# A change to a kernel

A Trainium2 kernel in raw Bass. Each change is traced through the code before it is run; then its result is given, and at the end why.

## The inputs

From the reference program:

~~~python
kernel_name = 'mk_sandwich_d4_jaxref_r8_2a1848'
~~~

The reference program's inputs, by name, type and shape:

~~~text
L0_attn_x: float32 [16, 256, 128]
L0_attn_v_first: float32 [8, 64, 128]
L0_attn_ln_pre_w: float32 [128]
L0_attn_ln_pre_b: float32 [128]
L0_attn_ln_attn_w: float32 [128]
L0_attn_ln_attn_b: float32 [128]
L0_attn_ln_ffn_w: float32 [128]
L0_attn_ln_ffn_b: float32 [128]
L0_attn_x_r: float32 [128]
L0_attn_x_w: float32 [128]
L0_attn_x_k: float32 [128]
L0_attn_x_v: float32 [128]
L0_attn_x_a: float32 [128]
L0_attn_x_g: float32 [128]
L0_attn_w0: float32 [128]
L0_attn_w1: float32 [128, 64]
L0_attn_w2: float32 [64, 128]
L0_attn_a0: float32 [128]
L0_attn_a1: float32 [128, 64]
L0_attn_a2: float32 [64, 128]
L0_attn_g1: float32 [128, 128]
L0_attn_g2: float32 [128, 128]
L0_attn_k_k: float32 [128]
L0_attn_k_a: float32 [128]
L0_attn_r_k: float32 [16, 8]
L0_attn_W_r: float32 [128, 128]
L0_attn_W_k: float32 [128, 128]
L0_attn_W_v: float32 [128, 128]
L0_attn_W_o: float32 [128, 128]
L0_attn_gn_w: float32 [128]
L0_attn_gn_b: float32 [128]
L0_attn_ffn_x_k: float32 [128]
L0_attn_W_ffn1: float32 [128, 512]
L0_attn_W_ffn2: float32 [512, 128]
L0_ffn_shared_w1: float32 [512, 128]
L0_ffn_shared_b1: float32 [512]
L0_ffn_shared_w2: float32 [128, 512]
L0_ffn_shared_b2: float32 [128]
L0_ffn_router_w: float32 [8, 128]
L0_ffn_router_b: float32 [8]
L0_ffn_spec_w1: float32 [8, 512, 128]
L0_ffn_spec_b1: float32 [8, 512]
L0_ffn_spec_w2: float32 [8, 128, 512]
L0_ffn_spec_b2: float32 [8, 128]
L1_attn_Wqkvg: float32 [512, 128]
L1_attn_bqkvg: float32 [512]
L1_attn_wave_frequency: float32 [16]
L1_attn_wave_damping: float32 [16]
L1_attn_wave_phase: float32 [16]
L1_attn_field_coupling: float32 [16, 16]
L1_attn_Wout: float32 [128, 128]
L1_attn_bout: float32 [128]
L1_ffn_wqkv: float32 [2, 128, 1536]
L1_ffn_q_scale: float32 [2, 64]
L1_ffn_k_scale: float32 [2, 64]
L1_ffn_wo: float32 [2, 512, 128]
L1_ffn_ln_g: float32 [2, 128]
L1_ffn_ln_b: float32 [2, 128]
L1_ffn_w1: float32 [2, 128, 682]
L1_ffn_b1: float32 [2, 682]
L1_ffn_w2: float32 [2, 341, 128]
L1_ffn_b2: float32 [2, 128]
L2_attn_W_in: float32 [128, 2320]
L2_attn_conv_w: float32 [256, 4]
L2_attn_conv_b: float32 [256]
L2_attn_delta_param: float32 [16]
L2_attn_W_gate: float32 [128, 256]
L2_attn_norm_w: float32 [256]
L2_attn_W_out: float32 [256, 128]
L2_ffn_gate_w: float32 [8, 128]
L2_ffn_w1: float32 [512, 8, 128]
L2_ffn_b1: float32 [8, 512]
L2_ffn_w2: float32 [128, 8, 512]
L2_ffn_b2: float32 [8, 128]
L3_attn_norm_scale: float32 [128]
L3_attn_w_in: float32 [128, 644]
L3_attn_conv_weight: float32 [4, 256]
L3_attn_conv_bias: float32 [256]
L3_attn_A_log: float32 [4]
L3_attn_dt_bias: float32 [4]
L3_attn_w_out: float32 [256, 128]
L3_ffn_ln1_weight: float32 [128]
L3_ffn_ln1_bias: float32 [128]
L3_ffn_ln2_weight: float32 [128]
L3_ffn_ln2_bias: float32 [128]
L3_ffn_qkv_weight: float32 [192, 128]
L3_ffn_proj_weight: float32 [128, 128]
L3_ffn_router_weight: float32 [128, 8]
L3_ffn_moe_w1: float32 [8, 128, 256]
L3_ffn_moe_w2: float32 [8, 256, 128]
~~~

## The kernel

This version passes the check below. Parts that the changes do not touch are left out, as marked.

~~~python
from contextlib import ExitStack
import numpy as np
import concourse.bass as bass
from concourse import mybir
F32 = mybir.dt.float32
BF16 = mybir.dt.bfloat16
ALU = mybir.AluOpType
ACT = mybir.ActivationFunctionType
AX = mybir.AxisListType
SEQS, SEQ, C = 16, 256, 128
P = 128
TILES = SEQS * SEQ // P
PAIRS = SEQS // 2
PT = 4
PN = PT * P
# ... lines 16 to 32 left out
        self.bank = [ctx.enter_context(nc.psum_tensor(f"bank{i}", [P, 512], F32)) for i in range(8)]
# ... lines 34 to 36 left out
    def sb(self, name, shape, dtype=F32, ctx=None):
        return (ctx or self.ctx).enter_context(self.nc.sbuf_tensor(name, shape, dtype))
    def sem(self, name):
        handle = self.nc.alloc_semaphore(name)
        self.semaphores.append(handle)
        return handle
# ... lines 43 to 46 left out
class Norm:
    def __init__(self, core, name, rows, eps, buffers):
        self.core, self.rows, self.eps = core, rows, eps
# ... lines 50 to 71 left out
    def power_shifted(self, pool, turn):
        pool.wait_ge(self.moments_ready, turn + 1)
        pool.tensor_tensor(self.rstd[:], self.shifted[:], self.core.minus_half[:, 0:self.rows],
                           ALU.pow).then_inc(self.rstd_ready, 1)
# ... lines 76 to 96 left out
    def __init__(self, core, name, keep_rows, turned, last=False, bank=7):
        self.core, self.keep_rows, self.turned, self.last = core, keep_rows, turned, last
# ... lines 99 to 113 left out
        core = self.core
# ... lines 115 to 117 left out
        last = dve.tensor_tensor(x, x, core.branch[:], ALU.add)
# ... lines 119 to 127 left out
        core = self.core
# ... lines 129 to 135 left out
    def pool(self, pool, i):
        self.of_branch.power(pool, i)
        if self.last:
            return
        self.of_x.power(pool, i)
        if self.keep_rows:
            pool.wait_ge(self.fresh_ready, i + 1)
            pool.tensor_copy(self.core.normed[:, bass.ds(i * PT, PT), :],
                             self.core.fresh[:]).then_inc(self.fresh_kept, 1)
# ... lines 145 to 154 left out
EXPERTS = 8
def top_two(core, name, ctx, logits, weights, normalised, act_exp):
    shape = [P, TILES, EXPERTS]
# ... lines 158 to 163 left out
    def wide(small):
# ... lines 165 to 204 left out
def moe_block(core, name, tail, shared, bias, normalised, chunks, capacity=None, source_t=None, base=None):
# ... lines 206 to 210 left out
    with ExitStack() as ctx:
        w1 = core.sb(f"{name}_w1", [P, heads, hidden], ctx=ctx)
# ... lines 213 to 232 left out
        weights_in, router_in = core.sem(f"{name}_weights_in"), core.sem(f"{name}_router_in")
# ... lines 234 to 256 left out
        def _(sp):
# ... lines 258 to 260 left out
            sp.dma_start(w1[:], dram[f"{name}_w1"]).then_inc(weights_in, 16)
# ... lines 262 to 269 left out
        def _(pe):
# ... lines 271 to 284 left out
            def pair(i, has_tail):
                def up(e):
# ... lines 287 to 424 left out
def sorted_moe(core, name, tail, parts, shared, normalised):
# ... lines 426 to 435 left out
    ALL_UNITS, MOST = ALL_GROUPS * GROUP, GROUP * max(groups_of)
    PE_OF = len(parts) * EXPERTS
# ... lines 438 to 445 left out
    with ExitStack() as ctx:
        sb = lambda n, shape, dtype=F32: core.sb(f"{name}_{n}", shape, dtype, ctx=ctx)
        sem = lambda n: core.sem(f"{name}_{n}")
# ... lines 449 to 454 left out
        picked, before = sb("picked", every), sb("before", every)
# ... lines 456 to 462 left out
        wide, by_unit = sb("wide", [P, PE_OF, MOST]), sb("by_unit", [1, ALL_UNITS, EXPERTS])
# ... lines 464 to 512 left out
        def _(sp):
# ... lines 514 to 560 left out
            for p in PARTS:
                low, high = first_group[p], first_group[p + 1] - 1
                if low == 0:
                    group(p, 0)
                    low = 1
# ... lines 566 to 570 left out
        def _(pe):
# ... lines 572 to 619 left out
            def up(g, k):
# ... lines 621 to 770 left out
        def _(dve):
# ... lines 772 to 809 left out
            for p in PARTS:
                low, high = first_pair[p] * PT, first_pair[p + 1] * PT
# ... lines 812 to 881 left out
            def mix(i):
# ... lines 883 to 931 left out
class TurnedNorm:
    def __init__(self, core, name, ctx, bank, eps=None):
        self.core, self.bank = core, bank
        self.norm = Norm(core, name, PT, core.eps if eps is None else eps, core.norm_buffers(name, PT, ctx))
        self.rows = core.sb(f"{name}_rows", [P, PT, C], ctx=ctx)
        self.rows_ready, self.turned = core.sem(f"{name}_rows_ready"), core.sem(f"{name}_turned")
# ... lines 938 to 941 left out
    def dve_rows(self, dve, i, row_of):
        dve.wait_ge(self.turned, i)
        self.norm.apply(dve, i, lambda r: self.rows[:, r, :], row_of).then_inc(self.rows_ready, 1)
    def pool(self, pool, i):
        self.norm.power(pool, i)
    def pe(self, pe, i):
# ... lines 948 to 951 left out
        last.then_inc(self.turned, 1)
    def act(self, act, i, out, scale, shift):
        act.wait_ge(self.turned, i + 1)
        return act.activation(out, self.bank[:], ACT.Identity, bias=shift, scale=scale).then_inc(self.taken, 1)
def attention_over_sequences(core):
    nc, dram = core.nc, core.dram
    HEADS, GROUPS, HD = 16, 4, 8
# ... lines 959 to 962 left out
    with ExitStack() as ctx:
        qkv = core.sb("attn_qkv", [P, TILES, GROUPS * GW], ctx=ctx)
        scores = core.sb("attn_scores", [P, LAGS, TILES * HEADS], ctx=ctx)
        mixed = core.sb("attn_mixed", [P, TILES, C], ctx=ctx)
# ... lines 967 to 969 left out
        cols = core.sb("attn_cols", [P, 4], ctx=ctx)
# ... lines 971 to 973 left out
        weights_in = core.sem("attn_weights_in")
        with ExitStack() as inner:
# ... lines 976 to 979 left out
            def _(sp):
                sp.dma_start(cols[:], dram["attn_cols"]).then_inc(weights_in, 16)
# ... lines 982 to 1028 left out
        with ExitStack() as inner:
# ... lines 1030 to 1081 left out
            def _(pe):
# ... lines 1083 to 1098 left out
                for lag in range(LAGS):
                    pe.wait_ge(pool_values, lag + 1)
                    pe.wait_ge(dve_values, lag + 1)
                    for b in range(PAIRS - 1, lag // 2 - 1, -1):
                        if lag == 0 and b == 0:
                            pe.wait_ge(share_ready, 1)
                        low = max(PT * b, 2 * lag)
# ... lines 1106 to 1111 left out
            def _(dve):
# ... lines 1113 to 1135 left out
                for lag in range(LAGS):
                    dve.tensor_tensor(of_lag(lag), of_lag(lag), top[:, first_of(lag):],
                                      ALU.subtract).then_inc(shifted, 1)
# ... lines 1139 to 1212 left out
def ssm_block(core, tail):
    nc, dram = core.nc, core.dram
    name = "ssm"
    HEADS, INNER, STATE, TAPS, CH = 16, 2 * C, 64, 4, 2
# ... lines 1217 to 1219 left out
    ROWS = 2 * HEADS
# ... lines 1221 to 1227 left out
    with ExitStack() as ctx:
        sb = lambda n, shape, dtype=F32: core.sb(f"{name}_{n}", shape, dtype, ctx=ctx)
        sem = lambda n: core.sem(f"{name}_{n}")
        wx, wdt = sb("wx", [P, INNER]), sb("wdt", [P, 2, ROWS])
        wbc, wgate, wout = sb("wbc", [P, 2 * EACH, P]), sb("wgate", [P, INNER]), sb("wout", [P, CH, C])
        taps, cols, head_cols = sb("taps", [P, CH, TAPS + 1]), sb("cols", [P, CH]), sb("head_cols", [P, 1])
        future = sb("future", [P, P], BF16)
        padded, conv = sb("padded", [P, CH, 2, SEQ + TAPS - 1]), sb("conv", [P, CH, PN])
# ... lines 1236 to 1245 left out
        raw, bent, magnitude, delta, logs, cum = (space[:, n * PN:(n + 1) * PN] for n in range(6))
        weights_in, zeroed, folded = sem("weights_in"), sem("zeroed"), sem("folded")
# ... lines 1248 to 1251 left out
        padded_ready, conv_ready, bend_ready, x_bent = (sem("padded_ready"), sem("conv_ready"), sem("bend_ready"),
# ... lines 1253 to 1369 left out
        def _(pe):
# ... lines 1371 to 1410 left out
            def two_units(n):
# ... lines 1412 to 1417 left out
                for part, (rows, width) in enumerate(((s[0], SEQ), (s[1], P))):
                    for b in range(2):
                        if part == 0:
                            wait_from(pe, mixer_done, n + b - SCORES + 1)
                        low = slice(b * STATE, (b + 1) * STATE)
# ... lines 1423 to 1472 left out
        def _(act):
            def take(i, kind, n):
                if kind == "x":
# ... lines 1476 to 1478 left out
                    act.activation(padded[:, n, :, TAPS - 1:], bank[:].rearrange("p (j t) -> p j t", j=2),
                                   ACT.Identity).then_inc(padded_ready, 1)
# ... lines 1481 to 1553 left out
        def _(dve):
            def convolve(i, steps):
                for k in steps:
                    for c in range(CH):
                        if k == 0:
                            dve.wait_ge(padded_ready, i * CH + c + 1)
# ... lines 1560 to 1604 left out
            def blend(n):
                dve.wait_ge(decay_done, n + 1)
                dve.wait_ge(scores_up, n + 1)
                if n % EACH == 0:
                    wait_from(dve, y_up, n // EACH - 1)
                dve.tensor_tensor(mixer[:, n % (2 * EACH), :], decay[:, n // QUAD % RING, n % QUAD, :], gbank[n % SCORES][:, 0:SPAN],
                                  ALU.mult).then_inc(mixer_done, 1)
# ... lines 1612 to 1660 left out
def mamba_block(core, tail):
    nc, dram = core.nc, core.dram
    name = "mamba"
    HEADS, INNER, STATE, TAPS, CH = 4, 2 * C, 64, 4, 2
    HD = INNER // HEADS
    SPAN = 3 * P
    ROWS = PAIRS * HEADS
# ... lines 1668 to 1671 left out
    with ExitStack() as ctx:
        sb = lambda n, shape, dtype=F32: core.sb(f"{name}_{n}", shape, dtype, ctx=ctx)
        sem = lambda n: core.sem(f"{name}_{n}")
        wx, wdt = sb("wx", [P, INNER]), sb("wdt", [P, PAIRS, ROWS])
        wbc, wgate, wout = sb("wbc", [P, 2 * STATE]), sb("wgate", [P, INNER]), sb("wout", [P, CH, C])
        taps, cols, head_cols = sb("taps", [P, CH, TAPS + 1]), sb("cols", [P, CH]), sb("head_cols", [ROWS, 2])
# ... lines 1678 to 1681 left out
        raw, bent, delta, logs, cum = (sb(n, [ROWS, PN]) for n in ("raw", "bent", "delta", "logs", "cum"))
        ones_dt = sb("ones_dt", [ROWS, SEQ])
        starts, dt_rows = sb("starts", [P, PT, ROWS]), sb("dt_rows", [P, PT, ROWS])
        padded, conv = sb("padded", [P, CH, 2, SEQ + TAPS - 1]), sb("conv", [P, CH, 2, SEQ])
# ... lines 1686 to 1689 left out
        weights_in, zeroed = sem("weights_in"), sem("zeroed")
# ... lines 1691 to 1697 left out
        padded_ready, conv_ready, x_bent = sem("padded_ready"), sem("conv_ready"), sem("x_bent")
        bc_ready, gate_ready, x_rows_ready = sem("bc_ready"), sem("gate_ready"), sem("x_rows_ready")
        masked, decay_done = sem("masked"), sem("decay_done")
        scores_up, mixer_done, mixed = sem("scores_up"), sem("mixer_done"), sem("mixed")
# ... lines 1702 to 1786 left out
        def _(pe):
# ... lines 1788 to 1799 left out
            def item(i, kind, n, steps=range(TAPS)):
# ... lines 1801 to 1809 left out
                elif kind == "conv":
                    pe.wait_ge(padded_ready, i * CH + CH)
# ... lines 1812 to 1841 left out
            def mix(q):
# ... lines 1843 to 1855 left out
                last.then_inc(mixed, 1)
# ... lines 1857 to 1902 left out
        def _(act):
            def take_in(i):
                act.wait_ge(in_turned, i + 1)
                act.activation(core.normed_t[:, of_pair(i)], (gbank[1], ybank[0])[i % 2][:], ACT.Identity,
                               scale=cols[:, 0:1]).then_inc(in_ready, 1)
            def take_x(i):
# ... lines 1909 to 1911 left out
                for c in range(CH):
                    bank = wait_up(act, i, "x", c)
                    act.activation(padded[:, c, :, TAPS - 1:], bank[:].rearrange("p (j t) -> p j t", j=2),
                                   ACT.Identity).then_inc(padded_ready, 1)
# ... lines 1916 to 1985 left out
        def _(dve):
# ... lines 1987 to 2001 left out
            def convolve(i, steps):
                if 0 in steps:
                    wait_from(dve, work_up, turn_of[i - 1, "turn_x", 0] + 1 if i > 0 else 0)
                    dve.wait_ge(padded_ready, i * CH + 1)
# ... lines 2006 to 2014 left out
            def take_rows(i):
                wait_from(dve, mixed, (i - 1) * 2 * CH)
                for c in range(CH):
# ... lines 2018 to 2020 left out
                    dve.tensor_tensor(by_head(x_rows[:, i % 2, :, c * P:(c + 1) * P]),
                                      by_head(bank[:].rearrange("p (t k) -> p t k", t=PT)),
                                      rates.broadcast_to([P, PT, 2, HD]), ALU.mult).then_inc(x_rows_ready, 1)
            def take_gated(i, j):
                dve.wait_ge(mixed, (i * 2 + j + 1) * CH)
# ... lines 2026 to 2048 left out
            def blend(n):
                i, u = divmod(n, UNITS)
                j = u // HEADS
                dve.wait_ge(decay_done, n + 1)
                dve.wait_ge(scores_up, i * 2 + j + 1)
                wait_from(dve, mixed, n // 2 - MIXED // 2 + 1)
                dve.tensor_tensor(mixer[:, n % MIXED, :], decay[:, n // HEADS % RING, n % HEADS, :], gbank[j][:, 0:SPAN],
                                  ALU.mult).then_inc(mixer_done, 1)
# ... lines 2057 to 2075 left out
            dve.tensor_tensor(delta[:], delta[:], bent[:], ALU.add).then_inc(delta_ready, 1)
# ... lines 2077 to 2135 left out
def local_layers(core, tail):
    nc, dram = core.nc, core.dram
    name = "local"
    LAYERS = 2
    STEPS = LAYERS * PAIRS
    HEADS, HD = 8, 64
# ... lines 2142 to 2144 left out
    FC = -(-HID // P)
# ... lines 2146 to 2180 left out
        return sum(len(items_at(items, before)) for before in range(step))
    def number(kind, step):
        items = bank1_items if kind in bank1_items else bank0_items
# ... lines 2184 to 2190 left out
    with ExitStack() as ctx:
        sb = lambda n, shape, dtype=F32: core.sb(f"{name}_{n}", shape, dtype, ctx=ctx)
        sem = lambda n: core.sem(f"{name}_{n}")
        wqkv, wo = sb("wqkv", [P, LAYERS, 3 * INNER]), sb("wo", [P, LAYERS, CH, C])
        w1, w2 = sb("w1", [P, LAYERS, FC, 2, P]), sb("w2", [P, LAYERS, FC, C])
        cols = sb("cols", [P, LAYERS, 3 + 2 * FC])
# ... lines 2197 to 2214 left out
        weights_in, tables_ready = sem("weights_in"), sem("tables_ready")
# ... lines 2216 to 2251 left out
        def _(sp):
# ... lines 2253 to 2271 left out
            for s in range(2 * STEPS):
                if live(s + 2):
                    shift(s + 2)
                for t, low in enumerate((slice(64, P), slice(0, 64))):
                    sp.wait_ge(a_down, a_number(s - 1, f"v{t}") + 1)
                    sp.dma_start(across[low, s % 2, :], values[low, 2 * (s % 2) + t, :]).then_inc(across_in[s % 2], 16)
        @block.tensor
        def _(pe):
# ... lines 2280 to 2299 left out
            def scores(i, u):
# ... lines 2301 to 2307 left out
                for w in range(WINDOWS):
# ... lines 2309 to 2312 left out
                    for half in range(2):
                        low = slice(half * HD, (half + 1) * HD)
# ... lines 2315 to 2324 left out
            def mix(i, u):
# ... lines 2326 to 2334 left out
                for rows, first, end in ((values[:, 2 * j, at], 0, 2), (across[:, j, at], 2, 3),
                                         (values[:, 2 * j + 1, at], 3, 4)):
                    for half in range(2):
                        low = slice(half * HD, (half + 1) * HD)
# ... lines 2339 to 2341 left out
            def late(step, u, point):
# ... lines 2343 to 2350 left out
                bank, up, down = bank_of(kind)
# ... lines 2352 to 2373 left out
                elif kind == "out":
                    pe.wait_ge(c0_down, number("a2", step) + 1)
                    pe.wait_ge(c1_down, number("a1", step) + 1)
# ... lines 2377 to 2385 left out
                last.then_inc(up, 1)
            def slot(i, u, has_next):
                j, h = divmod(u, CH)
                items = frame_items(2 * i + j)[h]
# ... lines 2390 to 2414 left out
        def _(act):
# ... lines 2416 to 2455 left out
            def late(step, u, point):
# ... lines 2457 to 2467 left out
                bank, up, down = bank_of(kind)
                l = layer_of(step - pairs_back[kind])
                act.wait_ge(up, number(kind, step) + 1)
                if kind == "turn_z":
                    act.activation(z_t[:], bank[:], ACT.Identity, bias=cols[:, l, 1:2],
                                   scale=cols[:, l, 0:1]).then_inc(down, 1)
# ... lines 2474 to 2476 left out
                else:
                    c = int(kind[1])
                    k = widths[c]
                    act.activation(bent[0:k, c, :], bank[0:k, :], ACT.Identity,
                                   bias=cols[0:k, l, 2 + FC + c:3 + FC + c]).then_inc(down, 1)
# ... lines 2482 to 2495 left out
            def slot(i, u, has_next):
                j, h = divmod(u, CH)
                items = frame_items(2 * i + j)[h]
# ... lines 2499 to 2506 left out
                for what in items[1:]:
# ... lines 2508 to 2522 left out
        def _(pool):
# ... lines 2524 to 2526 left out
            def other_half(s, j, m):
# ... lines 2528 to 2531 left out
                pool.tensor_tensor(
                    turned_part[:, m % 2, :].rearrange("p (h s d) -> p h s d", s=2, d=HD // 2), rows,
                    sines.broadcast_to([P, HEADS, 2, HD // 2]), ALU.mult).then_inc(part_ready, 1)
# ... lines 2535 to 2540 left out
            def normalise(i, u):
                pool.wait_ge(share_ready, i * UNITS + u + 1)
                pool.tensor_tensor(probs[:, u % 2], probs[:, u % 2], total[:, u % 2, :].unsqueeze(2).broadcast_to(
# ... lines 2544 to 2572 left out
        def _(dve):
# ... lines 2574 to 2587 left out
            def rotate(s, j, m):
# ... lines 2589 to 2592 left out
                dve.tensor_tensor(by_head, by_head, tables[:, s // 2 // PAIRS, part, t, 0, :].unsqueeze(1).broadcast_to(
# ... lines 2594 to 2598 left out
                dve.tensor_tensor(by_head, by_head, size[:, j, t, part, :].unsqueeze(2).broadcast_to(
# ... lines 2600 to 2615 left out
            def add_x1(step, kind):
                s = 2 * step if kind == "wo0" else 2 * step - 1
                bank, up, down = bank_of(kind)
                dve.wait_ge(up, number(kind, step) + 1)
# ... lines 2620 to 2624 left out
            def hide(step, c):
                kind = f"a{c}"
                bank, up, down = bank_of(kind)
                dve.wait_ge(up, number(kind, step) + 1)
# ... lines 2629 to 2631 left out
                dve.scalar_tensor_tensor(hidden[0:k, c, :], bank[0:k, :], cols[0:k, l, 2 + c:3 + c], bent[0:k, c, :],
                                         ALU.add, ALU.mult).then_inc(down, 1)
            def late(step, u):
                if u == 0 and occurs("a1", step):
# ... lines 2636 to 2639 left out
                elif u == 2 and occurs("out", step):
                    dve.wait_ge(c0_up, number("out", step) + 1)
                    rows, l = core.normed_t[:, pair_at(step - 2)], layer_of(step - 2)
                    dve.scalar_tensor_tensor(x2_t[:] if l == LAYERS - 1 else rows, cbank[0][:],
                                             cols[:, l, 2 + 2 * FC:3 + 2 * FC], rows,
# ... lines 2645 to 2691 left out
def wave_block(core, tail):
    nc, dram = core.nc, core.dram
    name = "wave"
    HEADS = 16
# ... lines 2696 to 2702 left out
    with ExitStack() as ctx:
        sb = lambda n, shape, dtype=F32: core.sb(f"{name}_{n}", shape, dtype, ctx=ctx)
        sem = lambda n: core.sem(f"{name}_{n}")
        w, wout, bout = sb("w", [P, 4, C]), sb("wout", [P, C]), sb("bout", [1, C])
        cols, params, time = sb("cols", [P, 4]), sb("params", [HEADS, 4]), sb("time", [HEADS, SEQ])
# ... lines 2708 to 2712 left out
        fade, padded = sb("fade", [HEADS, SEQ]), sb("padded", [HEADS, P + SEQ])
# ... lines 2714 to 2718 left out
        staged, wave_t, mixed = sb("staged", [P, 2, PT, C]), sb("wave_t", [P, 2, PN]), sb("mixed", [P, 2, 2, SEQ])
        weights_in, params_in, late_in = sem("weights_in"), sem("params_in"), sem("late_in")
# ... lines 2721 to 2724 left out
        up, bent, taken = sem("up"), sem("bent"), sem("taken")
        deposit_ready, field_up, field_down = sem("deposit_ready"), sem("field_up"), sem("field_down")
        wave_up, wave_down = sem("wave_up"), [sem("wave_down_even"), sem("wave_down_odd")]
        staged_ready, turned, wave_t_ready = sem("staged_ready"), sem("turned"), sem("wave_t_ready")
# ... lines 2729 to 2742 left out
        def _(sp):
            sp.dma_start(params[:], dram["wave_params"]).then_inc(params_in, 16)
            sp.dma_start(w[:], dram["wave_w"]).then_inc(weights_in, 16)
            sp.dma_start(cols[:], dram["wave_cols"]).then_inc(weights_in, 16)
# ... lines 2747 to 2751 left out
            sp.dma_start(kernel_rows, padded[:]).then_inc(kernel_out, 16)
# ... lines 2753 to 2756 left out
        def _(act):
# ... lines 2758 to 2764 left out
            for i in range(PAIRS):
                act.wait_ge(gate_up, i + 1)
                act.activation(gate[:, i, :], core.bank[i % 4][:], ACT.Sigmoid, bias=cols[:, 3:4]).then_inc(gate_done, 1)
# ... lines 2768 to 2777 left out
            for i in range(PAIRS):
                wait_from(act, taken, i - 1)
                for part in range(2):
                    bank = core.bank[3 * (i % 2) + part]
                    act.wait_ge(up, i * 3 + part + 1)
                    act.activation(ex[:, i % 2, part, :], bank[:], ACT.Exp, bias=cols[:, part:part + 1])
                    last = act.activation(pos[:, i % 2, part, :], bank[:], ACT.Relu, bias=cols[:, part:part + 1])
# ... lines 2785 to 2791 left out
            def stage(i):
                wait_from(act, turned, i - 1)
# ... lines 2794 to 2796 left out
            for i in range(PAIRS):
                act.wait_ge(turned, i + 1)
# ... lines 2799 to 2807 left out
        def _(pe):
# ... lines 2809 to 2820 left out
            for i in range(PAIRS):
                wait_from(pe, bent, i - 1)
                wait_from(pe, taken, i - 1)
                for part in range(3):
                    pe.matmul(core.bank[3 * (i % 2) + part][:], w[:, part, :], core.normed_t[:, i * PN:(i + 1) * PN],
                              start=True, stop=True).then_inc(up, 1)
# ... lines 2827 to 2847 left out
            def turn(i):
# ... lines 2849 to 2852 left out
                last.then_inc(turned, 1)
# ... lines 2854 to 2858 left out
            def project(i):
                pe.wait_ge(mixed_ready, i + 1)
                wait_from(pe, out_taken, i - 1)
                flat = mixed[:, i % 2].rearrange("p j t -> p (j t)")
# ... lines 2863 to 2881 left out
        def _(pool):
            with pool.Fori(0, PAIRS) as i:
                tail.pool(pool, i)
        @block.vector
        def _(dve):
# ... lines 2887 to 2896 left out
            dve.tensor_scalar(turns[:], turns[:], ROUNDER, None, ALU.subtract)
# ... lines 2898 to 2903 left out
            dve.tensor_scalar(coupling[:], coupling[:], stat[:, 2:3], None, ALU.subtract)
# ... lines 2905 to 2908 left out
            dve.memset(padded[:], 0.0)
# ... lines 2910 to 2918 left out
            dve.tensor_copy(coupling_wide[:], coupling[:].unsqueeze(2).broadcast_to([HEADS, HEADS, HD])).then_inc(
# ... lines 2920 to 2925 left out
            dve.tensor_scalar(padded[:, P:], fade[:], stat[:, 3:4], None, ALU.mult).then_inc(kernel_ready, 1)
            dve.wait_ge(weights_in, 32)
            for i in range(PAIRS):
# ... lines 2929 to 2934 left out
                dve.wait_ge(up, i * 3 + 3)
                wait_from(dve, field_up, i - 1)
                latest_first = lambda ap: ap.rearrange("p (t k) -> p t k", k=P)[:, :, ::-1]
                dve.scalar_tensor_tensor(deposit[:, half], latest_first(core.bank[3 * half + 2][:]), cols[:, 2:3],
# ... lines 2939 to 2951 left out
            def mix(i):
# ... lines 2953 to 2955 left out
                dve.tensor_tensor(mixed[:, i % 2, :, 0:SEQ - 1], coupled_rows[:, :, 0:SEQ - 1],
                                  query[:, i * 2:i * 2 + 2, 0:SEQ - 1], ALU.mult)
                dve.tensor_tensor(mixed[:, i % 2, :, SEQ - 1], coupled_rows[:, :, SEQ - 2],
# ... lines 2959 to 2974 left out
            for i in range(PAIRS):
                mix(i)
# ... lines 2977 to 2986 left out
def rwkv_block(core, tail, x_dram):
# ... lines 2988 to 2990 left out
    PH = 2
# ... lines 2992 to 3000 left out
    with ExitStack() as ctx:
        sb = lambda n, shape, dtype=F32, c=ctx: core.sb(f"{name}_{n}", shape, dtype, ctx=c)
        sem = lambda n: core.sem(f"{name}_{n}")
# ... lines 3004 to 3006 left out
        with ExitStack() as scanned:
            ssb = lambda n, shape: core.sb(f"{name}_{n}", shape, F32, ctx=scanned)
# ... lines 3009 to 3014 left out
def rwkv_arrays(core, sem, heads, heads_in, kept, arrays, GROUPS, HALF, DECAY, x_dram):
    nc, dram = core.nc, core.dram
    name = "rwkv"
    with ExitStack() as inner:
        isb = lambda n, shape, dtype=F32: core.sb(f"{name}_{n}", shape, dtype, ctx=inner)
        pre = Norm(core, "rwkv_pre", PT, core.eps, core.norm_buffers("rwkv_pre", PT, inner))
        attn = TurnedNorm(core, "rwkv_attn", inner, core.bank[3])
        rows, pre_rows = attn.rows, isb("pre_rows", [P, 2, C])
        cols = isb("cols", [P, 13])
        wide = isb("wide", [P, 5, C])
# ... lines 3025 to 3031 stand in the diff
        decay = [isb(f"decay{s}", [P, PN]) for s in range(2)]
        decay_two = [isb(f"decay_two{s}", [P, HALF]) for s in range(2)]
        keep = [isb(f"keep{s}", [P, 3, PN]) for s in range(2)]
        crossed, with_b = isb("crossed", [P, PN]), isb("with_b", [P, PN])
        ahead = isb("ahead", [P, 2, HALF])
        lengths = squares
        with_k = core.fresh[:].rearrange("p t c -> p (t c)")
# ... lines 3039 to 3046 stand in the diff
        key_done, squares_ready, lengths_up = sem("key_done"), sem("squares_ready"), sem("lengths_up")
        lengths_kept, lengths_ready, lengths_used = sem("lengths_kept"), sem("lengths_ready"), sem("lengths_used")
        crossed_ready, crossed_up = sem("crossed_ready"), sem("crossed_up")
        late_ready, late_up, late_used = sem("late_ready"), sem("late_up"), sem("late_used")
        rates_ready, keys_ready = sem("rates_ready"), sem("keys_ready")
        recv_ready, keep_ready, values_ready = sem("recv_ready"), sem("keep_ready"), sem("values_ready")
        home = dict(zip(("r", "w", "k", "v", "b", "d"), arrays))
        landed = {n: [sem(f"{n}_landed_{s}") for s in range(2)] for n in ("r", "w", "k", "v", "b", "d")}
        kept_in = [sem(f"kept_in_{s}") for s in range(2)]
        items = ["w1", "a1", "g1", "k", "a2", "w2", "r", "v", "g2"]
        NB = 3
        W = len(items)
        index = {kind: w for w, kind in enumerate(items)}
# ... lines 3060 to 3071 left out
        def _(sp):
# ... lines 3073 to 3079 left out
            for to, what in ((cols, "cols"), (low, "low"), (wide, "wide"), (high, "high")):
# ... lines 3081 to 3099 left out
        def _(pe):
            def cross(q):
                pe.wait_ge(crossed_ready, q + 1)
                for bank, moving in ((CROSSED, crossed[:]), (WITH_B, with_b[:]), (WITH_K, with_k)):
                    pe.matmul(core.bank[bank][:], heads[:, 0, :], moving, start=True, stop=True).then_inc(crossed_up, 1)
            def late(q):
                pe.wait_ge(late_ready, q + 1)
# ... lines 3107 to 3121 stand in the diff
                        last = pe.matmul(bank[:], high[:, n, :], bent_low[:, n, :], start=True, stop=True)
                    elif kind == "g2":
# ... lines 3124 to 3131 stand in the diff
                    if has_last and kind == "v":
                        late(i - 1)
                pe.wait_ge(squares_ready, i + 1)
                if has_last:
                    pe.wait_ge(late_used, i)
                pe.matmul(core.bank[LENGTHS][:], heads[:, 0, :], squares[:], start=True, stop=True).then_inc(lengths_up, 1)
                if has_next:
                    attn.pe(pe, i + 1)
            pe.wait_ge(ident_in, 16)
# ... lines 3141 to 3146 stand in the diff
            pair(PAIRS - 1, 1, has_next=False)
            cross(PAIRS - 1)
            late(PAIRS - 1)
        @block.scalar
# ... lines 3151 to 3157 stand in the diff
            def pair(i):
                s = i % 2
                r, w, k, v, b = sent[s]
                def take(kind, out, func, signal=None, rows=P, more=(), **args):
                    n = index[kind]
                    act.wait_ge(up, i * W + n + 1)
                    for other, its_func, its_scale in more:
# ... lines 3165 to 3173 left out
                take("w1", bent_low[:, 0, :], ACT.Tanh, low_ready[0], rows=C // 2)
                take("a1", bent_low[:, 1, :], ACT.Identity, low_ready[1], rows=C // 2)
                take("g1", bent_g[:], ACT.Sigmoid, low_ready[2])
# ... lines 3177 to 3180 left out
                take("k", k_raw[:], ACT.Identity, k_ready,
                     more=((w[:], ACT.Identity, cols[:, 10:11]), (squares[:], ACT.Square, cols[:, 10:11])))
                act.sem_inc(squares_ready, 1)
                free("b")
                take("a2", b[:], ACT.Sigmoid, a_ready, bias=cols[:, 9:10])
                take("w2", decay[s][:], ACT.Sigmoid, bias=cols[:, 8:9])
# ... lines 3187 to 3210 left out
            pad(0)
            for i in range(PAIRS):
                pair(i)
            send_keys(PAIRS - 1)
        @block.gpsimd
        def _(pool):
            pool.memset(core.minus_half[:], -0.5)
# ... lines 3218 to 3230 stand in the diff
                    dve.wait_ge(x_in[i], 16)
                else:
                    dve.wait_ge(x_in[2], 16 * (PAIRS - 2))
# ... lines 3234 to 3239 stand in the diff
                dve.drain()
                dve.tensor_tensor(x1, rows[:], pre_rows[:, 1, :].unsqueeze(1).broadcast_to([P, PT, C]), ALU.add)
                dve.drain()
# ... lines 3243 to 3259 stand in the diff
                dve.wait_ge(act_ready, q + 1)
                dve.tensor_tensor(with_k, k[:], r[:], ALU.mult)
                dve.tensor_tensor(even(decayed_r), even(d[:]), even(r[:]), ALU.mult)
                if q >= 2:
                    dve.wait_ge(landed["d"][s], 32 * (q // 2))
                dve.tensor_tensor(decay_two[s][:], even(d[:]), odd(d[:]), ALU.mult)
                dve.drain()
# ... lines 3267 to 3299 left out
            def key(i, s):
# ... lines 3301 to 3303 left out
                dve.tensor_scalar(lift[:], b[:], 1.0, cols[:, 11:12], ALU.subtract, ALU.mult)
# ... lines 3305 to 3308 left out
            def finish(q, s):
# ... lines 3310 to 3318 left out
                dve.wait_ge(g_ready, q + 1)
                dve.scalar_tensor_tensor(keep[s][:, 2, :], keep[s][:, 2, :], cols[:, 12:13], keep[s][:, 1, :],
                                         ALU.add, ALU.mult).then_inc(keep_ready, 1)
                dve.drain()
            def keep_lengths(i):
                dve.wait_ge(lengths_up, i + 1)
# ... lines 3325 to 3331 stand in the diff
                    normalise(i + 1)
                if i > 0:
                    across(i - 1, 1 - s)
                if i >= 2:
                    dve.wait_ge(landed["k"][s], 32 * (i // 2))
                key(i, s)
                if i > 0:
# ... lines 3339 to 3349 left out
def rwkv_scan(core, sem, arrays, mixed_out, out_sent, x_back, x_dram):
    nc = core.nc
    recv, recall_w, keys, values, rates, decays = arrays
    HD, PH = 8, 2
    PC = PH * HD
    ST = PC * HD
# ... lines 3356 to 3359 left out
    with ExitStack() as inner:
        isb = lambda n, shape: core.sb(f"rwkv_{n}", shape, F32, ctx=inner)
        to_sa, to_out = isb("to_sa", [P, 2, CK, 3, ST]), isb("to_out", [P, 2, CK, 2, ST])
        rows_of, values_of = isb("rows_of", [P, 2, CK, 4, PC]), isb("values_of", [P, 2, CK, 2, PC])
        recalled, removed, added = isb("recalled", [P, 2, 3, ST]), isb("removed", [P, 2, 2, ST]), isb("added", [P, 2, 2, ST])
        sa, shown = isb("sa", [P, 2, PC]), isb("shown", [P, 2, CK, 2, ST])
        outputs = isb("outputs", [P, 2, PC, OUT * 2 * CK])
        nothing = isb("nothing", [P, ST])
# ... lines 3368 to 3375 left out
        def _(act):
            def stage(m):
# ... lines 3378 to 3384 left out
                def spread(out, array):
                    for h in range(PH):
                        act.activation(out[:, :, h * HD * HD:(h + 1) * HD * HD].rearrange("p c (i j) -> p c i j", j=HD),
                                       array[:, h * HD:(h + 1) * HD, :].rearrange("p j c -> p c j").unsqueeze(2)
                                       .broadcast_to([P, CK, HD, HD]), ACT.Identity)
# ... lines 3390 to 3424 left out
        def _(pe):
# ... lines 3426 to 3459 left out
            with pe.Fori(2, BLOCKS // 2) as h:
# ... lines 3461 to 3465 left out
        def _(pool):
            def add(c, slot, k):
# ... lines 3468 to 3470 left out
                shape = [P, 2 * PH, HD, HD]
                if not (isinstance(c, int) and c < 2):
                    pool.wait_ge(state_ready, c)
                pool.tensor_tensor(out.rearrange("p (a i) j -> p a i j", i=HD),
                                   v.rearrange("p (a i) o -> p a i o", i=HD).broadcast_to(shape),
                                   key.broadcast_to(shape), ALU.mult).then_inc(added_ready, 1)
# ... lines 3477 to 3481 left out
            with pool.Fori(0, BLOCKS // 2 - 1) as h:
# ... lines 3483 to 3486 left out
        def _(dve):
            dve.memset(nothing[:], 0.0).then_inc(cleared, 1)
            def steps(m, slot):
                dve.wait_ge(staged, m + 1)
                for k in range(CK):
# ... lines 3492 to 3495 left out
                    dve.tensor_tensor(recalled[:, s], state.unsqueeze(1).broadcast_to([P, 3, ST]), to_sa[:, slot, k],
# ... lines 3497 to 3501 left out
                    shape = [P, PH, HD, HD]
                    for a in range(2):
                        dve.tensor_tensor(
                            removed[:, s, a].rearrange("p (h i j) -> p h i j", h=PH, j=HD),
                            sa[:, a].rearrange("p (h i) -> p h i", i=HD).unsqueeze(3).broadcast_to(shape),
                            rows_of[:, slot, k, a, :].rearrange("p (h j) -> p h j", j=HD).unsqueeze(2).broadcast_to(
                                shape), ALU.mult).then_inc(removed_ready, 1)
                    if k == 0 and not (isinstance(m, int) and m < 2):
                        dve.wait_ge(summed, m - 1)
                    now = dve.tensor_tensor(shown[:, slot, k], state.unsqueeze(1).broadcast_to([P, 2, ST]),
                                            to_out[:, slot, k], ALU.mult)
                    now.then_inc(shown_ready, 1)
            steps(0, 0)
            steps(1, 1)
            with dve.Fori(1, BLOCKS // 2 - 1) as h:
# ... lines 3517 to 3520 left out
def rwkv_out(core, tail, heads, kept, mixed_out, x_back):
    nc, dram = core.nc, core.dram
    name = "rwkv"
    HC = 4
    with ExitStack() as inner:
        isb = lambda n, shape, dtype=F32: core.sb(f"{name}_{n}", shape, dtype, ctx=inner)
        ffn = TurnedNorm(core, "rwkv_ffn", inner, core.bank[1])
        cols, wo = isb("out_cols", [P, 5]), isb("wo", [P, C])
        w1, w2 = isb("w1", [P, HC * P]), isb("w2", [P, HC, C])
        own, others = isb("own", [P, PN]), isb("others", [P, PN])
        gate, extra = isb("gate", [P, 2, PN]), isb("centred", [P, PN])
        spread, gated = isb("spread", [P, PN]), isb("gated", [P, PN])
        padded, delta, mix = isb("padded2", [P, 2, SEQ + 1]), isb("delta2", [P, 2, SEQ]), isb("mix2", [P, 2, SEQ])
        relu, hidden = isb("relu", [P, HC, PN]), isb("hidden", [P, HC, PN])
        weights_in, own_in, gate_in = sem2(core, "weights_in"), sem2(core, "own_in"), sem2(core, "gate_in")
# ... lines 3536 to 3539 left out
        padded_ready, mix_ready = sem2(core, "padded_ready"), sem2(core, "mix_ready")
# ... lines 3541 to 3544 left out
        def _(sp):
            for to, what in ((cols, "out_cols"), (wo, "wo"), (w1, "w1"), (w2, "w2")):
# ... lines 3547 to 3557 left out
        def _(pe):
# ... lines 3559 to 3574 left out
            def pair(i, has_tail, has_next=True):
# ... lines 3576 to 3587 left out
                pe.wait_ge(mix_ready, i + 1)
                pe.wait_ge(relu_done, i * HC)
                for f in range(HC):
                    pe.matmul(core.bank[2 + f][:], w1[:, f * P:(f + 1) * P], mix[:].rearrange("p j t -> p (j t)"),
# ... lines 3592 to 3597 left out
            with pe.Fori(1, PAIRS - 1) as i:
# ... lines 3599 to 3603 left out
        def _(act):
            act.wait_ge(weights_in, 64)
            def square(i):
# ... lines 3607 to 3609 left out
                act.activation(spread[:], core.bank[0][:], ACT.Ln, bias=cols[:, 4:5])
                act.drain()
                act.activation(spread[:], spread[:], ACT.Exp, scale=-0.5).then_inc(rooted, 1)
            def pair(i, has_tail, has_next=True):
                if has_next:
                    square(i + 1)
                act.wait_ge(mix_ready, i)
                ffn.act(act, i, padded[:, :, 1:], cols[:, 0:1], cols[:, 1:2])
                act.drain()
                act.sem_inc(padded_ready, 1)
# ... lines 3620 to 3633 left out
            with act.Fori(1, PAIRS - 1) as i:
# ... lines 3635 to 3638 left out
        def _(pool):
# ... lines 3640 to 3644 left out
            with pool.Fori(1, PAIRS) as i:
# ... lines 3646 to 3648 left out
        def _(dve):
            dve.wait_ge(weights_in, 64)
            dve.memset(padded[:], 0.0)
# ... lines 3652 to 3660 left out
            def centre(i):
                dve.wait_ge(mean_up, i + 1)
                dve.tensor_tensor(extra[:], own[:], core.bank[0][:], ALU.subtract)
                dve.drain()
                dve.sem_inc(centred_ready, 1)
            def gate_out(i):
                dve.wait_ge(gate_in, (i + 1) * 16)
                dve.wait_ge(rooted, i + 1)
                dve.scalar_tensor_tensor(extra[:], extra[:], cols[:, 3:4], gate[:, 0, :], ALU.mult, ALU.mult)
# ... lines 3670 to 3680 left out
            def pair(i, has_tail, has_next=True):
# ... lines 3682 to 3695 left out
                dve.wait_ge(padded_ready, i + 1)
                dve.tensor_tensor(delta[:], padded[:, :, 0:SEQ], padded[:, :, 1:], ALU.subtract)
                dve.drain()
                dve.wait_ge(hidden_up, i * HC)
                dve.scalar_tensor_tensor(mix[:], delta[:], cols[:, 2:3], padded[:, :, 1:], ALU.mult,
                                         ALU.add).then_inc(mix_ready, 1)
# ... lines 3702 to 3710 left out
            with dve.Fori(1, PAIRS - 1) as i:
# ... lines 3712 to 3718 left out
def build(nc, dram, out, blocks=("rwkv", "moe0", "wave", "local", "ssm", "moe2", "mamba", "attn3")):
    with ExitStack() as ctx:
        core = Core(nc, ctx, dram)
        capacity = -(-TILES * P * 2 * 5 // (EXPERTS * 4))
        if "rwkv" in blocks:
            rwkv_block(core, Tail(core, "rwkv", keep_rows=True, turned=True), dram["x"])
            core.end_of_block()
        if "moe0" in blocks:
            sorted_moe(core, "moe0", Tail(core, "moe0", keep_rows=False, turned=True, bank=6), (4, 4), True, True)
            core.end_of_block()
        if "wave" in blocks:
            wave_block(core, Tail(core, "wave", keep_rows=False, turned=True))
            core.end_of_block()
        if "local" in blocks:
            local_layers(core, Tail(core, "local", keep_rows=False, turned=True))
            core.end_of_block()
        if "ssm" in blocks:
            ssm_block(core, Tail(core, "ssm", keep_rows=True, turned=True))
            core.end_of_block()
        if "moe2" in blocks:
            sorted_moe(core, "moe2", Tail(core, "moe2", keep_rows=True, turned=False), (4, 4), False, False)
            core.end_of_block()
        if "mamba" in blocks:
            mamba_block(core, Tail(core, "mamba", keep_rows=True, turned=False))
            core.end_of_block()
        if "attn3" in blocks:
            attention_over_sequences(core)
            core.end_of_block()
            moe_block(core, "moe3", Tail(core, "moe3", keep_rows=False, turned=False, last=True), shared=False,
# ... lines 3748 to 3755 left out
def arrange(inputs):
    a = {k: np.ascontiguousarray(v) for k, v in inputs.items()}
# ... lines 3758 to 3764 left out
    def records(w1, w2, b1, b2):
        e, f, d = w1.shape
        rows = [w1.transpose(2, 0, 1), b1.reshape(e, f // P, P).transpose(2, 0, 1), np.broadcast_to(b2[None], (P, e, d)),
                w2.reshape(e, d, f // P, P).transpose(3, 0, 2, 1).reshape(P, e, f)]
        return np.concatenate(rows, axis=2).transpose(1, 0, 2)
    for name, parts in (("moe0", (4, 4)), ("moe2", (4, 4))):
# ... lines 3771 to 3774 left out
        rows += [np.broadcast_to(v.astype(np.float32), (P, v.size)) for v in (step, np.tile(goes_on, EXPERTS), expert > 0)]
        out[f"{name}_tables"] = np.concatenate(rows, axis=1)
    out["moe0_records"] = records(a["L0_ffn_spec_w1"], a["L0_ffn_spec_w2"], a["L0_ffn_spec_b1"], a["L0_ffn_spec_b2"])
    out["moe0_own"] = records(*(a[f"L0_ffn_shared_{n}"][None] for n in ("w1", "w2", "b1", "b2")))[0]
    out["moe0_router"] = a["L0_ffn_router_w"].T
    out["moe0_router_b"] = np.broadcast_to(a["L0_ffn_router_b"], (P, EXPERTS))
# ... lines 3781 to 3783 left out
    w1, w2 = a["L3_ffn_moe_w1"], a["L3_ffn_moe_w2"]
    out["moe3_w1"] = w1.transpose(1, 0, 2)
# ... lines 3786 to 3829 left out
    for w, (low, high) in enumerate(((0, 1), (0, 1), (2, 1), (2, 3))):
        key = np.concatenate([64 * low + np.arange(64), 64 * high + np.arange(64)])
# ... lines 3832 to 3834 left out
    hid = a["L1_ffn_w2"].shape[1]
    fc = -(-hid // P)
    def padded(v):
        return np.concatenate([v, np.zeros((*v.shape[:-1], fc * P - hid), v.dtype)], axis=-1)
    for l in range(2):
        w1, b1 = a["L1_ffn_w1"][l], a["L1_ffn_b1"][l]
        out[f"local{l}_wqkv"] = a["L1_ffn_wqkv"][l]
        out[f"local{l}_wo"] = a["L1_ffn_wo"][l].reshape(4, P, C).transpose(1, 0, 2)
        both = np.stack([padded(w1[:, :hid]), padded(w1[:, hid:])])
        out[f"local{l}_w1"] = both.reshape(2, C, fc, P).transpose(1, 2, 0, 3)
        out[f"local{l}_w2"] = padded(a["L1_ffn_w2"][l].T).reshape(C, fc, P).transpose(2, 1, 0)
        out[f"local{l}_cols"] = np.concatenate(
            [a["L1_ffn_ln_g"][l][:, None], a["L1_ffn_ln_b"][l][:, None], padded(b1[:hid]).reshape(fc, P).T,
             padded(b1[hid:]).reshape(fc, P).T, a["L1_ffn_b2"][l][:, None]], axis=1)
# ... lines 3849 to 3892 left out
~~~

## The check

Each version is built for the chip and then run in the instruction-level simulator with its race detector on. The run must end, and the outputs must be finite and agree with the reference within bounds. A version can fail by a data race, a semaphore race, a deadlock, NaN or inf, wrong values, a read of memory that it has not written, or a refusal by the build. The simulator fills memory that was never written with NaN and refuses most reads of bytes that still belong to an earlier tile. The race detector takes semaphore waits and drains, with what follows from them, as order. Queue order serves between TensorE's matmuls and transposes, except in the row-tile case below; on another engine it does not order a compute instruction's write after an earlier compute instruction's read, whatever the distance. It also counts as data races, when nothing orders them, two engines on one PSUM bank and 32-partition quadrant, reads included; two matmuls from different row tiles of one tiling mode into one bank and quadrant; and two Pool instructions in which different Q7 cores both read or both write the same 16 partitions, the cores being counted from each operand's start partition. A wait on an engine's compute instruction covers its earlier compute instructions. Most reads of SBUF or PSUM bytes last written under another tensor's name are refused, padding included.

## Change 1, to the kernel above

~~~diff
--- before.py
+++ after.py
@@ -3025,7 +3025,9 @@
         low = isb("low", [P, 2, C // 2])
         high = isb("high", [C // 2, 2, C])
         padded = isb("padded", [P, 2, SEQ + 1])
-        delta, mix = isb("delta", [P, 2, SEQ]), isb("mix", [P, 6, 2, SEQ])
+        wide_past, low_past = isb("wide_past", [P, 4, C]), isb("low_past", [P, 2, C // 2])
+        mix_of = {"r": 0, "w1": 1, "k": 2, "v": 3, "a1": 4, "g1": 5}
+        part_of = {"r": 0, "k": 1, "v": 2, "g1": 3}
         bent_low, bent_g = isb("bent_low", [C // 2, 2, PN]), isb("bent_g", [P, PN])
         k_raw, lift, squares = isb("k_raw", [P, PN]), isb("lift", [P, PN]), isb("squares", [P, PN])
         sent = [[isb(f"sent_{n}{s}", [P, PN]) for n in ("r", "w", "k", "v", "b")] for s in range(2)]
@@ -3039,8 +3041,9 @@
         decayed_r = core.branch[:].rearrange("p t c -> p (t c)")
         product = lift
         weights_in, rows_in, ident_in = sem("weights_in"), sem("rows_in"), sem("ident_in")
+        padding_ready = sem("padding_ready")
         x_in = [sem("x_in_first"), sem("x_in_second"), sem("x_in_rest")]
-        padded_ready, mix_ready, up = sem("padded_ready"), sem("mix_ready"), sem("up")
+        padded_ready, weights_split, up = sem("padded_ready"), sem("weights_split"), sem("up")
         down = [sem(f"down_{b}") for b in range(3)]
         low_ready = [sem("low_w_ready"), sem("low_a_ready"), sem("low_g_ready")]
         k_ready, a_ready, act_ready, g_ready = sem("k_ready"), sem("a_ready"), sem("act_ready"), sem("g_ready")
@@ -3107,15 +3110,19 @@
                 pe.matmul(core.bank[LATE][:], heads[:, 0, :], crossed[:], start=True, stop=True)
                 pe.matmul(core.bank[BONUS][:], heads[:, 1, :], with_k, start=True, stop=True).then_inc(late_up, 1)
             def pair(i, s, has_last=True, has_next=True):
-                pe.wait_ge(mix_ready, i + 1)
+                pe.wait_ge(padded_ready, i + 1)
+                now, past = padded[:, :, 1:], padded[:, :, 0:SEQ]
+                def mixed(out, of_now, of_past):
+                    out = out.rearrange("p (j t) -> p j t", j=2)
+                    pe.matmul(out, of_now, now, start=True, stop=False)
+                    return pe.matmul(out, of_past, past, start=False, stop=True)
                 for w, kind in enumerate(items):
                     bank = core.bank[w % NB]
                     if not (isinstance(i, int) and i == 0 and w < NB):
                         pe.wait_ge(down[w % NB], i * (W // NB) + w // NB)
-                    mixed = lambda n: mix[:, n].rearrange("p j t -> p (j t)")
                     if kind in ("w1", "a1"):
                         n = int(kind == "a1")
-                        last = pe.matmul(bank[0:C // 2, :], low[:, n, :], mixed(4 if n else 1), start=True, stop=True)
+                        last = mixed(bank[0:C // 2, :], low[:, n, :], low_past[:, n, :])
                     elif kind in ("w2", "a2"):
                         n = int(kind == "a2")
                         pe.wait_ge(low_ready[n], i + 1)
@@ -3124,8 +3131,7 @@
                         pe.wait_ge(low_ready[2], i + 1)
                         last = pe.matmul(bank[:], wide[:, 4, :], bent_g[:], start=True, stop=True)
                     else:
-                        part = ("r", "k", "v", "g1").index(kind)
-                        last = pe.matmul(bank[:], wide[:, part, :], mixed((0, 2, 3, 5)[part]), start=True, stop=True)
+                        last = mixed(bank[:], wide[:, part_of[kind], :], wide_past[:, part_of[kind], :])
                     last.then_inc(up, 1)
                     if has_last and kind == "a2":
                         cross(i - 1)
@@ -3141,6 +3147,7 @@
             attn.pe(pe, 0)
             pe.wait_ge(weights_in, 16 * 4)
             pe.wait_ge(heads_in, 16)
+            pe.wait_ge(weights_split, 1)
             pair(0, 0, has_last=False)
             with pe.Fori(1, PAIRS - 1) as i:
                 pair(i, None)
@@ -3151,7 +3158,7 @@
         def _(act):
             act.wait_ge(weights_in, 16 * 4)
             def pad(i):
-                act.wait_ge(mix_ready, i)
+                act.wait_ge(padding_ready, 1)
                 attn.act(act, i, padded[:, :, 1:], cols[:, 0:1], cols[:, 1:2])
                 act.drain()
                 act.sem_inc(padded_ready, 1)
@@ -3218,13 +3225,26 @@
             pool.memset(core.eps[:], EPS)
             pool.memset(core.ones_row[:], 1.0)
             pool.drain()
-            with pool.Fori(0, PAIRS) as i:
+            def split_weights():
+                pool.wait_ge(weights_in, 16 * 4)
+                for kind, n in mix_of.items():
+                    whole, past = ((wide[:, part_of[kind], :], wide_past[:, part_of[kind], :]) if kind in part_of else
+                                   (low[:, int(kind == "a1"), :], low_past[:, int(kind == "a1"), :]))
+                    pool.tensor_tensor(past, whole, cols[:, 2 + n:3 + n].broadcast_to([P, past.shape[1]]), ALU.mult)
+                pool.drain()
+                for whole, past in ((wide[:, 0:4, :], wide_past), (low, low_past)):
+                    pool.tensor_tensor(whole[:], whole[:], past[:], ALU.subtract)
+                pool.drain()
+                pool.sem_inc(weights_split, 1)
+            pre.power_shifted(pool, 0)
+            attn.pool(pool, 0)
+            split_weights()
+            with pool.Fori(1, PAIRS) as i:
                 pre.power_shifted(pool, i)
                 attn.pool(pool, i)
         @block.vector
         def _(dve):
-            dve.memset(padded[:], 0.0)
-            dve.drain()
+            dve.memset(padded[:], 0.0).then_inc(padding_ready, 1)
             def normalise(i):
                 x1 = core.normed[:, bass.ds(i * PT, PT), :]
                 if i < 2:
@@ -3234,6 +3254,8 @@
                 pre.find_scaled(dve, lambda r: core.normed[:, i * PT + r, :], 1.0 + EPS, EPS * EPS)
                 if i == 0:
                     dve.wait_ge(rows_in, 16)
+                else:
+                    dve.wait_ge(attn.turned, i)
                 pre.apply(dve, i, lambda r: rows[:, r, :], lambda r: core.normed[:, i * PT + r, :])
                 dve.drain()
                 dve.tensor_tensor(rows[:], rows[:], pre_rows[:, 0, :].unsqueeze(1).broadcast_to([P, PT, C]), ALU.mult)
@@ -3243,17 +3265,6 @@
                 attn.norm.find_moments(dve, lambda r: core.normed[:, i * PT + r, :])
             def turn_rows(i):
                 attn.dve_rows(dve, i, lambda r: core.normed[:, i * PT + r, :])
-            def blend(i):
-                dve.wait_ge(padded_ready, i + 1)
-                dve.wait_ge(weights_in, 16 * 4)
-                dve.wait_ge(up, i * W)
-                dve.tensor_tensor(delta[:], padded[:, :, 0:SEQ], padded[:, :, 1:], ALU.subtract)
-                dve.drain()
-                for n in range(6):
-                    dve.scalar_tensor_tensor(mix[:, n], delta[:], cols[:, 2 + n:3 + n], padded[:, :, 1:],
-                                             ALU.mult, ALU.add)
-                dve.drain()
-                dve.sem_inc(mix_ready, 1)
             def products(q, s):
                 r, w, k, v, b = sent[s]
                 d = decay[s]
@@ -3325,7 +3336,6 @@
                 dve.tensor_scalar(lengths[:], core.bank[LENGTHS][:], 1e-24, None, ALU.max).then_inc(lengths_kept, 1)
             def pair(i):
                 s = i % 2
-                blend(i)
                 if i > 0:
                     products(i - 1, 1 - s)
                 if i < PAIRS - 1:
~~~

### Trace

1. The hunks in order.
- Buffers: `delta` and `mix` [P,6,2,SEQ] go. `wide_past` [P,4,C], `low_past` [P,2,C//2] and the maps `mix_of` and `part_of` come.
- Semaphores: `mix_ready` goes; `padding_ready` and `weights_split` come.
- PE `pair`: it waits on `padded_ready`. Six projections become two accumulating matmuls each in banks 0 to 2.
- PE prologue: it waits on `weights_split`.
- ACT `pad`: it waits on `padding_ready` 1 instead of `mix_ready` i.
- Pool: turn 0 is peeled, `split_weights` is inserted, and the Fori starts at 1.
- DVE: the memset increments `padding_ready` and its drain goes. `normalise(i)` waits on `attn.turned` for i > 0. `blend` goes, with its waits on `padded_ready`, `weights_in` and `up`.

2. Arithmetic. The old input was now + mu·(past − now), with mu = `cols[:, 2 + n:3 + n]`, one value per input channel. That channel is the contraction partition. The new past weight is W·mu and the new now weight is W − W·mu, and the sum of the two products is the same. Old slots were w1→1, a1→4, and (r,k,v,g1)→(0,2,3,5), which `mix_of` repeats. The `wide` parts r,k,v,g1→0..3 match `part_of`. `wide[:, 4]` (g2) is not altered, since the subtraction covers `wide[:, 0:4, :]`. The values agree apart from fp32 rounding.

3. Matmul shapes. `now` and `past` are [P,2,256] with a row step of 257 elements. The output, `bank[:]` or `bank[0:64, :]`, is viewed as [.,2,256], which is 512 fp32 and one bank. The first matmul has start=True and the second start=False, on the same quadrants and columns with nothing between them on PE. By the Trainium skill's PSUM page the first clears the bits and sets those it writes, so the second adds. The increment `last.then_inc(up, 1)` sits on the second, so the `up` count stays nine per pair.

4. Pool split. Do its instructions see finished data? `pool.wait_ge(weights_in, 16 * 4)` covers cols, low, wide and high, the four DMAs. The first loop reads whole weights and writes the past ones. A drain separates it from the in-place subtraction, which reads `past` and rewrites `whole`. Then come a drain and `pool.sem_inc(weights_split, 1)`. All operands are SBUF starting at partition 0, so each Q7 core stays in its own partitions, and the drain covers that as well. The broadcast shapes are [P,1]→[P,128] and [P,1]→[P,64]. PE reads neither `wide` nor `low` before `pe.wait_ge(weights_split, 1)`; `attn.pe(pe, 0)` comes earlier and works on rows. Both past tensors are fully written before any read.

5. Could Pool's new wait block the start? Pool does turn 0 of both norms first, so `normalise(0)` and `turn_rows(0)` get their rstd. The weight DMAs were already required by ACT's first wait. In `normalise(1)` DVE waits for Pool turn 1, which follows the split. Nothing printed makes the DMAs depend on that. Turns 0, then 1 to 7, give the same eight turns as Fori(0, 8).

6. Is `padded` safe as a direct PE operand? Column 0: the DVE memset increments `padding_ready`, ACT waits for it before writing, and PE waits for ACT's `padded_ready` after a drain. The chain orders both the zero column and the write after the memset. Reuse: can ACT's `pad(i+1)` overwrite while PE still reads pair i? `attn.act` begins with `act.wait_ge(self.turned, i + 1)`, which for turn i+1 means `turned` ≥ i+2. That increment is issued by `attn.pe(pe, i + 1)` at the end of PE `pair(i)`, behind all projections. TensorE matmuls complete in order, so the increment covers the reads. For i = 0 the value is 2, for i = 3 it is 5, and the last pair has no successor.

7. `rows` reuse. `normalise(i)` writes `rows` through `pre.apply`, and PE reads `rows` in `attn.pe(i-1)`. Formerly `padded_ready` in `blend` implied that read was over. Now `dve.wait_ge(attn.turned, i)` needs i increments, turns 0 to i−1. For i = 1 that is `attn.pe(0)`; for i = 7 it is `attn.pe(6)`, at the end of PE pair 5. DVE is then in pair 6 and has already issued `turn_rows(6)`. Could this wait stall for ever? The removed `blend(6)` already required `padded_ready` 7, hence `turned` 7, so the new wait is no stronger. No cycle is added.

8. DVE writes that `up >= i*W` used to hold back. `products(q)` rewrites `with_k`, `crossed` and `with_b`; PE `cross(q-1)` and `late(q-1)` read them in PE pair q. `finish(q-1)` consumes the late results; its wait for them is among the left-out lines, but it must follow `late_up` to read that bank. `late_up` is on the last matmul of `late`, so it covers cross too. `finish(q-1)` belongs to DVE pair q, before `products(q)` in pair q+1. Its exact call line is left out.

9. ACT writes that the old `mix_ready` held back through `up`. ACT rewrites `k_raw` and `sent[s]` in pair i, while DVE read them in `key(i-1)` and `products(i-2)`. The new chain is DVE rows_ready(i) → `attn.pe(i)` → `turned` → `pad(i)` → `padded_ready` → PE → `up`. Does rows_ready follow those reads? In DVE `pair` the printed order is products, normalise, across, landed wait, `key(i, s)`, with no `turn_rows` among them. So `turn_rows(i+1)` lies after `key(i)`, and its increment covers the key, products and across reads. Whatever sits after `turn_rows` loses its old order. `finish` and `keep_lengths` may be there, and their buffers have `late_used`, `lengths_kept`, `lengths_used` and `kept_in`, with waits partly left out.

10. PSUM against DVE. The LENGTHS bank is rewritten by PE pair i after `cross(i-1)` has waited for `crossed_ready` i, from DVE pair i, which lies beyond `keep_lengths(i-1)` in DVE's order. Banks 0 to 2 are guarded by `down`.

11. DVE's dropped `weights_in` wait. `key` reads `cols[:, 11:12]` together with `b`, ACT's a2 output; `finish` reads cols after `g_ready`. ACT waited for `weights_in` 64 first, so those signals carry it. The precise wait in `key` is left out. The dropped drain after the memset guarded `padded`, which DVE no longer touches.

12. Space shrinks: 14336 bytes per partition go and 2560 come. The net semaphore count grows by one.

13. Weighing. No printed line yields a fault. The riskiest new access is PE reading `padded` directly while ACT refills it, closed by `act.wait_ge(self.turned, i + 1)`. What remains is a possible race on `squares` or another buffer whose waits are left out and which leaned on `mix_ready`. The forecast is a pass.

Verdict before the run: it passes the check (chance of passing: 82 in 100).

### Result

The version passed the check. It also gave the right result on a Trainium2 chip.

## Why change 1 passed

A near version failed with a data race:

~~~text
RaceCondition: Single-core race (core 0)
WRITE(rwkv_attn_rows) without proper synchronization with prior op READ(rwkv_attn_rows) which is PE instruction #1, but this WRITE is only synchronized with PE instructions through #0.
Prior Instruction I-166 :  PE Matmult wait:S[rwkv_attn_taken]>=0 out=[dt.float32@bank3_set:[[512, 128], [1, 128]]] in=[dt.float32@ident_set:[[128, 128], [1, 128]], dt.float32@rwkv_attn_rows_set:[[512, 128], [1, 128]]] start_tensor_calc=True stop_tensor_calc=True is_transpose=True tile_size=(128, 128) tile_position=(0, 0) 
[cut]
~~~

From that version to this one:

~~~diff
--- before.py
+++ after.py
@@ -3237,6 +3237,8 @@
                 pool.drain()
                 pool.sem_inc(weights_split, 1)
+            pre.power_shifted(pool, 0)
+            attn.pool(pool, 0)
             split_weights()
-            with pool.Fori(0, PAIRS) as i:
+            with pool.Fori(1, PAIRS) as i:
                 pre.power_shifted(pool, i)
                 attn.pool(pool, i)
@@ -3253,4 +3255,6 @@
                 if i == 0:
                     dve.wait_ge(rows_in, 16)
+                else:
+                    dve.wait_ge(attn.turned, i)
                 pre.apply(dve, i, lambda r: rows[:, r, :], lambda r: core.normed[:, i * PT + r, :])
                 dve.drain()
~~~

The easiest place to break was `rows`. `normalise(i)` rewrites it through `pre.apply`, while PE transposes the previous pair out of it in `attn.pe`.

In the earlier kernel `blend(i)` ran first on DVE. Its `dve.wait_ge(padded_ready, i + 1)` followed ACT's `act.wait_ge(self.turned, i + 1)`, which PE's `last.then_inc(self.turned, 1)` met. Removing `blend` removed that chain. The new `dve.wait_ge(attn.turned, i)` restores it directly: i increments cover turns 0 to i−1.

The near version lacks that line. Its message names a WRITE to `rwkv_attn_rows` against a PE transpose that reads it (`wait:S[rwkv_attn_taken]>=0`), PE instruction #1, while the write is synchronised only through #0. The writing instruction is not named; it is likely `pre.apply` in `normalise(1)`. The other differing lines, which peel Pool's turn 0 ahead of `split_weights()`, do not order DVE's write after PE's read.

Elsewhere `padded` is kept by `attn.pe(pe, i + 1)` standing behind all projections of pair i. That rests on the skill's statement that TensorE matmuls complete in program order. The deciding rule, that a write needs a wait covering another engine's earlier read, comes from the message and the skill's account of unsynchronised engines.

The trace in hindsight. Step 7 decided it: it asked what `blend` had protected in `rows`, found `dve.wait_ge(attn.turned, i)` and counted it right, with i = 1 covered by `attn.pe(0)` and i = 7 by `attn.pe(6)`. Its check that the wait is no stronger than the removed one also holds. Step 13 ranked `padded` as the riskiest access, while the near run points at `rows`; both had been closed. Steps 8, 9, 10 and 11 rested partly on left-out lines: the placing of `finish` and `keep_lengths`, and the waits in `key`. The pass settles those doubts for the checker, and the chip run gave the right result.

To carry over. When a block is removed from one engine's stream, list the waits it held and, for each buffer that engine writes later, find the wait that still orders the write after the other engines' reads of the previous turn.
